# A change to a kernel

A Trainium2 kernel in raw Bass. Each change is traced through the code before it is run; then its result is given, and at the end why.

## The inputs

From the reference program:

~~~python
kernel_name = 'mk_sandwich_d2_jaxref_r8_4fbc19'
~~~

The reference program's inputs, by name, type and shape:

~~~text
L0_attn_hidden_states: float32 [1, 2048, 256]
L0_attn_Wq: float32 [256, 256]
L0_attn_bq: float32 [256]
L0_attn_Wk: float32 [256, 256]
L0_attn_bk: float32 [256]
L0_attn_Wv: float32 [256, 256]
L0_attn_bv: float32 [256]
L0_ffn_router_w: float32 [8, 256]
L0_ffn_gate_up_proj: float32 [8, 256, 1024]
L0_ffn_down_proj: float32 [8, 512, 256]
L0_ffn_shared_gate_w: float32 [256, 512]
L0_ffn_shared_up_w: float32 [256, 512]
L0_ffn_shared_down_w: float32 [512, 256]
L1_attn_in_proj_w: float32 [2112, 256]
L1_attn_conv1d_weight: float32 [1536, 1, 4]
L1_attn_conv1d_bias: float32 [1536]
L1_attn_z_bias: float32 [512]
L1_attn_D: float32 [64]
L1_attn_out_proj_w: float32 [256, 512]
L1_ffn_gate_W_packed: int32 [2048, 128]
L1_ffn_gate_scales: float32 [2048, 8]
L1_ffn_up_W_packed: int32 [2048, 128]
L1_ffn_up_scales: float32 [2048, 8]
L1_ffn_down_W_packed: int32 [256, 1024]
L1_ffn_down_scales: float32 [256, 64]
~~~

## The kernel

This version passes the check below. Parts that the changes do not touch are left out, as marked.

~~~python
import concourse.bass as bass
import numpy as np
from concourse import mybir
from contextlib import ExitStack
F32 = mybir.dt.float32
BF16 = mybir.dt.bfloat16
I32 = mybir.dt.int32
U32 = mybir.dt.uint32
I16 = mybir.dt.int16
ALU = mybir.AluOpType
ACT = mybir.ActivationFunctionType
AX = mybir.AxisListType
P = 128
T = 2048
NT = T // P
H = 256
CT = H // P
EPS = 1e-5
NH, HD = 16, 16
HG = 4
NG = NH // HG
HALF = 64
TP = T + 2 * HALF
SLOTS = 64
VW = 32
SUM = HD
COMBOS = [(0, 0), (0, 1), (0, 2), (1, 0), (1, 1), (2, 0)]
KS = len(COMBOS) * HD
PADROW = KS
KMAX, KALL = KS + 1, P
# ... lines 31 to 37 left out
        self.sem, self.n = sem, 0
# ... lines 39 to 44 left out
def residual_and_stats(nc, g, y, first, name, out=None, source=None, routed=False, counted=False):
    with ExitStack() as ctx:
        sem = lambda n: nc.alloc_semaphore(f"{name}_{n}")
        sb = lambda n, s, d=F32: ctx.enter_context(nc.sbuf_tensor(f"{name}_{n}", s, d))
        stats = g.stats
        mv = sb("mv", [P, NT, 2])
        ve = sb("ve", [P, NT])
        sd = sb("sd", [P, NT])
# ... lines 53 to 55 left out
        QT = NT // 4
# ... lines 57 to 62 left out
        with nc.Block() as block:
# ... lines 64 to 134 left out
            def _(act):
                if not first:
                    act.wait_ge(y_var, 1)
                    act.activation(sd[:, :], ve[:, :], ACT.Sqrt).then_inc(y_sd, 1)
                    act.wait_ge(y_scale, 1)
                    with act.Fori(0, NT // 4) as b:
                        for u in range(4):
                            t = b * 4 + u
                            act.activation(y[:, t, :], y[:, t, :], ACT.Identity, bias=shift[:, bass.ds(t, 1)],
                                           scale=g.rstd[:, bass.ds(t, 1)]).then_inc(y_norm, 1)
                if out is None:
# ... lines 146 to 152 stand in the diff
            k2 = g.kst.bitcast(F32)
            n = 0
            for r0, r1, e, cols, value in ((PADROW, KALL, slice(0, 2), (0, TP), ONES),
                                           (PADROW, KMAX, 0, (0, TP), 0.0),
                                           (0, PADROW, slice(0, 2), (0, HALF), 0.0),
                                           (0, PADROW, slice(0, 2), (HALF + T, TP), 0.0)):
                dve.memset(k2[r0:r1, e, :, cols[0] // 2:cols[1] // 2], value).then_inc(rows, 1)
                n += 1
                dve.wait_ge(rows, n)
            dve.wait_ge(made, 4)
            for cols in ((0, HALF), (HALF + T, TP)):
                dve.memset(g.kst[PADROW:KMAX, :, :, cols[0]:cols[1]], PAD_SCORE).then_inc(rows, 1)
# ... lines 165 to 167 left out
        def _(pool):
            pool.memset(g.ident[:, :], 0.0).then_inc(zeroed, 1)
            pool.wait_ge(zeroed, 1)
            pool.affine_select(out=g.ident[:, :], in_=g.ident[:, :], compare_op=ALU.not_equal,
                               fill=1.0, base=0, pattern=[[-1, P]],
                               channel_multiplier=1).then_inc(made, 1)
            pool.wait_ge(made, 1)
            pool.tensor_copy(g.identb[:, :], g.ident[:, :]).then_inc(made, 1)
            pool.wait_ge(made, 2)
            pool.memset(g.qst.bitcast(F32)[PADROW:KALL, :, :, :], ONES).then_inc(made, 1)
            pool.wait_ge(made, 3)
            pool.wait_ge(rows, 1)
# ... lines 180 to 187 stand in the diff
    for i in range(4):
        step(i, [k for k in range(3) if k <= i], i % 2)
    with eng.Fori(2, NT // 2) as b:
        for u in range(2):
# ... lines 192 to 197 stand in the diff
        sb = lambda n, s, d=F32: ctx.enter_context(nc.sbuf_tensor(f"proj_{n}", s, d))
        pb = lambda n, s, d=F32: ctx.enter_context(nc.psum_tensor(f"proj_{n}", s, d))
        w = sb("w", [P, 3, CT, H])
# ... lines 201 to 206 stand in the diff
        rest = sb("rest", [P, 2, 2 * CT, P])
        parts = sb("parts", [P, 3, 2 * CT, T], BF16)
        sq = sb("sq", [P, 2, CT, P])
        vrow = sb("vrow", [P, 2, NH, VW])
        qrow = sb("qrow", [P, 2, H])
        zero = sb("zero", [HALF, NH * VW])
        psT = pb("psT", [P, 2, 512])
        psQK = pb("psQK", [P, 2, 2 * CT * P])
# ... lines 215 to 258 stand in the diff
                pool.memset(heads[:, :, :], 1.0).then_inc(preset, 1)
                pool.wait_ge(preset, 1)
                pool.affine_select(out=heads[:, :, :], in_=heads[:, :, :], compare_op=ALU.is_ge, fill=0.0,
                                   base=0, pattern=[[P, CT], [-HD, NH]], channel_multiplier=1).then_inc(preset, 1)
                pool.wait_ge(preset, 2)
                pool.affine_select(out=heads[:, :, :], in_=heads[:, :, :], compare_op=ALU.is_ge, fill=0.0,
                                   base=HD - 1, pattern=[[-P, CT], [HD, NH]], channel_multiplier=-1).then_inc(preset, 1)
                pool.memset(vrow[:, :, :, :], 0.0).then_inc(preset, 1)
# ... lines 267 to 365 stand in the diff
                        mm.then_inc(norm_done, 1)
# ... lines 367 to 373 stand in the diff
        sb = lambda n, s, d=F32: ctx.enter_context(nc.sbuf_tensor(f"pick_{n}", s, d))
        pb = lambda n, s, d=F32: ctx.enter_context(nc.psum_tensor(f"pick_{n}", s, d))
        hrow = sb("hrow", [SLOTS, NH])
        gq = sb("gq", [SLOTS, NH, HD])
# ... lines 378 to 382 left out
        (own, found, turned, hrow_ready, placed, gathered, q_turned, split, stored) = [sem(n) for n in (
            "own", "found", "turned", "hrow_ready", "placed", "gathered", "q_turned", "split", "stored")]
        with nc.Block() as block:
# ... lines 386 to 417 left out
            def _(pe):
                pe.wait_ge(found, 1)
                pe.transpose(psI[:, 0:NH], g.idxf[:, :], g.ident[0:NH, 0:NH]).then_inc(turned, 1)
                pe.wait_ge(gathered, 16 * NH)
                rows = gq[:, :, :].rearrange("s h d -> s (h d)")
                for c in range(CT):
                    mm = pe.transpose(psQ[:, c * SLOTS:(c + 1) * SLOTS], rows[:, c * P:(c + 1) * P],
                                      g.ident[0:SLOTS, 0:SLOTS])
                mm.then_inc(q_turned, 1)
            @block.sync
            def _(sp):
                sp.wait_ge(split, 1)
                for i in range(3):
# ... lines 431 to 440 stand in the diff
def before(n0, i):
    return n0 + (max(i, 0) if isinstance(i, int) else i)
def head_groups(eng, step, lag, each=None):
    with eng.Fori(0, NG // 2) as hp:
        for e in range(2):
            n0 = hp * (2 * NB) + e * NB
            if each is not None:
                each(hp, e, n0)
            for i in range(PRE):
                step(e, n0, i, i, [k for k in range(lag + 1) if k <= i])
            with eng.Fori(PRE // 4, NB // 4) as b:
# ... lines 452 to 455 left out
def local_attention(nc, g):
    with ExitStack() as ctx:
        sem = lambda n: nc.alloc_semaphore(f"loc_{n}")
        sb = lambda n, s, d=F32: ctx.enter_context(nc.sbuf_tensor(f"loc_{n}", s, d))
        pb = lambda n, s, d=F32: ctx.enter_context(nc.psum_tensor(f"loc_{n}", s, d))
        kst = g.kst
        qst = g.qst
# ... lines 463 to 471 left out
        cx = sb("cx", [P, 2, HG, HD])
        psS = pb("psS", [P, 2, HG, 2 * P])
        psX = pb("psX", [P, HG, 2, P])
        psM = pb("psM", [P, HG * P])
        psO = pb("psO", [P, 4 * P])
        (own, preset, scored, maxed, mchain, split, rows_done, rows_copied, x_done, exp_done, pv_done,
         oT_copied, back, den_ready, cx_ready) = [sem(n) for n in (
# ... lines 479 to 485 stand in the diff
        def turned(i, j):
            return psS[:, (j - 1) % 2, 0, 0:P].rearrange("p (h w) -> p h w", w=VW)
        with nc.Block() as block:
            @block.sync
            def _(sp):
                def stacks(e, h0):
                    load_stack(sp, qst[:, e, :, :], kq[:, 0, h0, :, :], 0, T, 0, stacked[e])
                    load_stack(sp, kst[:, e, :, :], kq[:, 1, h0, :, :], 1, T, HALF, stacked[e])
                def next_stacks(hp, e, n0):
# ... lines 495 to 497 left out
                    else:
                        stacks(0, bass.ds(((hp + 1) % (NG // 2)) * (2 * HG), HG))
                    hg[0] = (hp * 2 + e) * HG
                hg = [0]
                def step(e, n0, i, j, live):
                    if 0 in live:
                        sp.wait_ge(pv_done, before(n0, i - 3))
                        sp.dma_start(vt[:, j % VR, :, :],
                                     g.v_dram[bass.ds(i * P, 2 * P), bass.ds(hg[0] * VW, HG * VW)]
                                     .rearrange("(k p) n -> p k n", p=P)).then_inc(v_in[j % VR], 16)
                    if 5 in live:
                        s = (j - 5) % 2
# ... lines 510 to 520 stand in the diff
                me = Tally(own)
                me.mark(pool.memset(zero[:, :], 0.0))
                me.done(pool)
                me.mark(pool.memset(mparts[:, :, :, :], 0.0))
# ... lines 525 to 527 left out
                pool.sem_inc(preset, 1)
                def step(e, n0, i, j, live):
                    s = j % 2
                    pool.wait_ge(maxed, n0 + i + 1)
                    pool.wait_ge(rows_done, before(n0, i - 1))
                    pool.tensor_tensor(mparts[:, s, :, 1], nmax[:, s, :], zero[:, :], ALU.add).then_inc(mchain, 1)
                    pool.wait_ge(mchain, n0 + i + 1)
                    pool.tensor_tensor(mparts[:, s, :, 2], nmax[:, s, :], mparts[:, s, :, 1],
                                       ALU.subtract).then_inc(split, 1)
# ... lines 537 to 561 left out
                def step(e, n0, i, j, live):
                    if 4 in live:
                        s = (j - 4) % 2
                        c = turned(i, j)
                        dve.wait_ge(back, n0 + i - 3)
                        dve.reciprocal(rden[:, s, :], c[:, :, SUM]).then_inc(den_ready, 1)
                        dve.wait_ge(den_ready, n0 + i - 3)
                        dve.wait_ge(cx_out[s], (n0 + i - 4 - s) * 8)
                        dve.tensor_tensor(cx[:, s, :, :], c[:, :, 0:HD],
                                          rden[:, s, :].unsqueeze(2).to_broadcast([P, HG, HD]),
                                          ALU.mult).then_inc(cx_ready, 1)
                    if 0 in live:
                        s = j % 2
                        dve.wait_ge(scored, n0 + i + 1)
                        dve.wait_ge(split, before(n0, i - 1))
                        dve.tensor_reduce(out=nmax[:, s, :], in_=psS[:, s, :, :], axis=AX.X, op=ALU.max,
                                          negate=True).then_inc(maxed, 1)
                    search(i)
                head_groups(dve, step, 4, begin)
            @block.scalar
            def _(act):
                def step(e, n0, i, j, live):
                    if 1 in live:
                        act.wait_ge(rows_done, n0 + i)
                        act.activation(qst[PADROW:KALL, e, :, bass.ds((i - 1) * P, P)],
                                       psM[PADROW:KALL, :].rearrange("p (h n) -> p h n", n=P),
                                       ACT.Copy).then_inc(rows_copied, 1)
                    if 2 in live:
                        s = (j - 2) % 2
                        act.wait_ge(x_done, n0 + i - 1)
                        act.wait_ge(pv_done, before(n0, i - 3))
                        act.activation(probs[:, s, :, :, :], psX[:, :, :, :], ACT.Exp,
                                       scale=HD ** -0.5).then_inc(exp_done, 1)
                    if 3 in live:
                        s = (j - 3) % 2
                        act.wait_ge(pv_done, n0 + i - 2)
                        act.wait_ge(back, before(n0, i - 4))
                        act.activation(oT[:, s, :], psO[:, 0:P], ACT.Copy).then_inc(oT_copied, 1)
                head_groups(act, step, 3)
            @block.tensor
# ... lines 602 to 608 stand in the diff
                        pe.wait_ge(maxed, before(n0, i - 1))
                        pe.wait_ge(cx_ready, before(n0, i - 4))
                        for h in range(HG):
                            mm = pe.matmul(psS[:, s, h, :], qst[0:KMAX, e, h, bass.ds(i * P, P)],
                                           kst[0:KMAX, e, h, bass.ds(i * P, 2 * P)], start=True, stop=True)
                        mm.then_inc(scored, 1)
                    if 4 in live:
# ... lines 616 to 619 left out
                        pe.transpose(psS[:, (j - 1) % 2, 0, 0:P], oT[:, s, :], g.ident[:, :]).then_inc(back, 1)
# ... lines 621 to 652 left out
def global_attention(nc, g):
    PAIRS = HG // 2
    with ExitStack() as ctx:
        sem = lambda n: nc.alloc_semaphore(f"glo_{n}")
        sb = lambda n, s, d=F32: ctx.enter_context(nc.sbuf_tensor(f"glo_{n}", s, d))
        pb = lambda n, s, d=F32: ctx.enter_context(nc.psum_tensor(f"glo_{n}", s, d))
        kst = g.kst
# ... lines 660 to 679 left out
        turn = sem("turn")
        swapped = [sem(f"swapped{e}") for e in range(2)]
        ends_out = [sem(f"ends_out{e}") for e in range(2)]
        stacked = [sem(f"stacked{e}") for e in range(2)]
        v_in = [sem(f"v_in{e}") for e in range(2)]
        g_in = [sem(f"g_in{e}") for e in range(2)]
        kq = g.qk_dram.rearrange("i (m h d) t -> i m h d t", m=2, d=HD)
        with nc.Block() as block:
# ... lines 688 to 787 left out
            def _(pe):
                pe.wait_ge(preset, 1)
                with pe.Fori(0, NG // 2) as hp:
                    for e in range(2):
# ... lines 792 to 807 left out
                        def rows(s):
# ... lines 809 to 841 left out
NE = 8
FI = 512
FT = FI // P
NS = NT + NE - 1
def mixture(nc, g, router_w, gate_up, down, shared_gate, shared_up, shared_down):
    with ExitStack() as ctx:
        sem = lambda n: nc.alloc_semaphore(f"moe_{n}")
        sb = lambda n, s, d=F32: ctx.enter_context(nc.sbuf_tensor(f"moe_{n}", s, d))
# ... lines 850 to 853 left out
        sd = sb("sd", [P, FT, H])
        xnT = sb("xnT", [P, CT, T])
# ... lines 856 to 861 left out
def router(nc, g, router_w, gate_up, down, shared_gate, shared_up, shared_down, wgu, wd, sg, su, sd, xnT, xr,
           logits, experts_in, shared_in, zeros_out):
    with ExitStack() as ctx:
        sem = lambda n: nc.alloc_semaphore(f"rt_{n}")
        sb = lambda n, s, d=F32: ctx.enter_context(nc.sbuf_tensor(f"rt_{n}", s, d))
        pb = lambda n, s, d=F32: ctx.enter_context(nc.psum_tensor(f"rt_{n}", s, d))
        rw = sb("rw", [P, CT, NE])
        rows = sb("rows", [NE, H])
        xT = sb("xT", [P, 2, CT, P])
        xn = sb("xn", [P, 2, H])
# ... lines 872 to 876 left out
        psT = [pb(f"psT{u}", [P, 512]) for u in range(2)]
# ... lines 878 to 906 left out
                def step(i, live, u):
                    if 0 in live:
                        dve.wait_ge(turned, tiles(i - 1))
                        dve.tensor_scalar(xn[:, u, :], g.x[:, i, :], g.mean[:, bass.ds(i, 1)],
                                          g.rstd[:, bass.ds(i, 1)], ALU.subtract, ALU.mult).then_inc(normed, 1)
                    if 2 in live:
                        dve.wait_ge(logit_done, i - 1)
                        dve.tensor_copy(logits[:, i - 2, :], psL[u][:, 0:NE]).then_inc(logit_ready, 1)
# ... lines 915 to 931 left out
                def step(i, live, u):
                    if 0 in live:
                        act.wait_ge(turned, i + 1)
                        act.wait_ge(logit_done, tiles(i - 1))
                        act.activation(xT[:, u, :, :].rearrange("p c n -> p (c n)"), psT[u][:, 0:H],
                                       ACT.Copy).then_inc(xT_ready, 1)
                        act.activation(xnT[:, :, bass.ds(i * P, P)],
                                       psT[u][:, 0:H].rearrange("p (c n) -> p c n", n=P), ACT.Copy).then_inc(all_T, 1)
# ... lines 940 to 950 left out
                def step(i, live, u):
                    if 0 in live:
                        pe.wait_ge(normed, i + 1)
                        pe.wait_ge(all_T, tiles(i - 1))
                        for c in range(CT):
                            mm = pe.transpose(psT[u][:, c * P:(c + 1) * P], xn[:, u, c * P:(c + 1) * P],
                                              g.ident[:, :])
                        mm.then_inc(turned, 1)
                    if 1 in live:
                        t, v = i - 1, 1 - u
                        pe.wait_ge(xT_ready, t + 1)
                        pe.wait_ge(logit_ready, tiles(t - 1))
                        for c in range(CT):
                            mm = pe.matmul(psL[v][:, 0:NE], xT[:, v, c, :], rw[:, c, :],
                                           start=(c == 0), stop=(c == CT - 1))
                        mm.then_inc(logit_done, 1)
                pipelined(pe, step)
def experts(nc, g, wgu, wd, sg, su, sd, xnT, xr, logits, experts_in, shared_in, zeros_out):
    with ExitStack() as ctx:
        sem = lambda n: nc.alloc_semaphore(f"ex_{n}")
        sb = lambda n, s, d=F32: ctx.enter_context(nc.sbuf_tensor(f"ex_{n}", s, d))
        pb = lambda n, s, d=F32: ctx.enter_context(nc.psum_tensor(f"ex_{n}", s, d))
# ... lines 973 to 981 left out
        tiles = sb("tiles", [P, NE])
# ... lines 983 to 1019 left out
        with nc.Block() as block:
# ... lines 1021 to 1048 left out
                def step(s, u, live):
                    if 0 in live:
                        if not isinstance(s, int) or s >= 2:
                            sp.wait_ge(xs_turned, s - 1)
                        sp.dma_start(xs[:, u, :], g.xr_dram[bass.ds(s * P, P), :]).then_inc(xs_in[u], 16)
                    if 4 in live:
                        sp.wait_ge(ys_ready, s - 3)
                        sp.dma_start(g.yr_dram[bass.ds((s - 4) * P, P), :], ys[:, u, :]).then_inc(ys_out[u], 16)
# ... lines 1057 to 1118 left out
                def step(s, u, live):
                    if 1 in live:
                        v = 1 - u
                        dve.wait_ge(rsilu, s)
                        if not isinstance(s, int) or s >= 3:
                            dve.wait_ge(hid_turned, s - 2)
                        dve.tensor_tensor(hid[:, v, :], silur[:, v, :], banks[2 * v + 1][:, :],
                                          ALU.mult).then_inc(hid_ready, 1)
                    if 3 in live:
                        v = 1 - u
                        dve.wait_ge(yr_done, s - 2)
                        if not isinstance(s, int) or s >= 5:
                            dve.wait_ge(ys_out[v], (s - 3 - v) * 8)
                        dve.tensor_copy(ys[:, v, :], banks[6][:, 0:H]).then_inc(ys_ready, 1)
# ... lines 1133 to 1166 left out
            def _(pe):
# ... lines 1168 to 1171 left out
                for t in range(NT - 1):
                    rest = NT - 1 - t
# ... lines 1174 to 1248 left out
HT = T // 2
# ... lines 1250 to 1252 left out
def project_state(nc, g, xc, z, alog, in_w, conv_w, conv_b, z_bias):
    ET = CONV_T + XT
    with ExitStack() as ctx:
        sem = lambda n: nc.alloc_semaphore(f"ps_{n}")
        sb = lambda n, s, d=F32: ctx.enter_context(nc.sbuf_tensor(f"ps_{n}", s, d))
        pb = lambda n, s, d=F32: ctx.enter_context(nc.psum_tensor(f"ps_{n}", s, d))
        xnT = flat(g.y[:, :, :]).rearrange("p (c n) -> p c n", c=CT)
        xn = sb("xn", [P, 2, H])
# ... lines 1261 to 1272 left out
        NQ = T // 512
        with nc.Block() as block:
            @block.sync
            def _(sp):
                sp.dma_start(cw[:, :, :], conv_w.rearrange("(m p) a k -> p m (a k)", p=P)).then_inc(const_in, 16)
                sp.dma_start(cb[:, :], conv_b.rearrange("(m p) -> p m", p=P),
                             allow_slow_non_contiguous=True).then_inc(const_in, 16)
# ... lines 1280 to 1424 left out
def decays(nc, g, alog, decT, D):
    with ExitStack() as ctx:
        sem = lambda n: nc.alloc_semaphore(f"dc_{n}")
        sb = lambda n, s, d=F32: ctx.enter_context(nc.sbuf_tensor(f"dc_{n}", s, d))
        pb = lambda n, s, d=F32: ctx.enter_context(nc.psum_tensor(f"dc_{n}", s, d))
# ... lines 1430 to 1437 left out
        parts = sb("parts", [P, 3, HT], BF16)
# ... lines 1439 to 1526 left out
def scan(nc, g, xc, z, decT):
    KD = 3 + 3 * GV
    with ExitStack() as ctx:
        sem = lambda n: nc.alloc_semaphore(f"sc_{n}")
        sb = lambda n, s, d=F32: ctx.enter_context(nc.sbuf_tensor(f"sc_{n}", s, d))
        pb = lambda n, s, d=F32: ctx.enter_context(nc.psum_tensor(f"sc_{n}", s, d))
        QW, WINDOW = 96, (0, 24, 40, 64)
# ... lines 1534 to 1561 left out
        x_in = [sem(f"x_in{u}") for u in range(2)]
# ... lines 1563 to 1565 left out
        zeroed = sem("zeroed")
        turn = sem("turn")
# ... lines 1568 to 1575 left out
        with nc.Block() as block:
            @block.sync
            def _(sp):
                def load_x(c, u):
                    cols = bass.ds(c * P, P)
                    sp.dma_start(xr[:, u, :, :], xc[:, 0:XT, cols]).then_inc(x_in[u], 16)
                    sp.dma_start(Br[:, :, :], xc[:, XT:2 * XT, cols]).then_inc(b_in, 16)
                def load_bz(c):
                    cols = bass.ds(c * P, P)
# ... lines 1585 to 1830 left out
def project_out(nc, g, z, out_w):
    with ExitStack() as ctx:
        sem = lambda n: nc.alloc_semaphore(f"po_{n}")
        sb = lambda n, s, d=F32: ctx.enter_context(nc.sbuf_tensor(f"po_{n}", s, d))
        pb = lambda n, s, d=F32: ctx.enter_context(nc.psum_tensor(f"po_{n}", s, d))
# ... lines 1836 to 1840 left out
        w_in, x_in, turned, w_ready, y_done, y_copied, y_stats = [sem(n) for n in (
# ... lines 1842 to 1900 left out
MLP = 2048
MT = MLP // P
BLK = 32
def unpack(nc, g, w1T, w2T, mats):
    CODES = MLP * H // 2 // P
    with ExitStack() as ctx:
        sem = lambda n: nc.alloc_semaphore(f"up_{n}")
        sb = lambda n, s, d=F32: ctx.enter_context(nc.sbuf_tensor(f"up_{n}", s, d))
        pb = lambda n, s, d=F32: ctx.enter_context(nc.psum_tensor(f"up_{n}", s, d))
        codes = sb("codes", [P, 3, CODES], I32)
        scales = sb("scales", [P, 3, 2 * CODES // BLK])
# ... lines 1912 to 1919 left out
        (bits, magf_ready, sign_ready, chain, magf_used, sign_used, low, high, turned, evac) = [sem(n) for n in (
            "bits", "magf_ready", "sign_ready", "chain", "magf_used", "sign_used", "low", "high", "turned",
            "evac")]
# ... lines 1923 to 1931 left out
        with nc.Block() as block:
# ... lines 1933 to 1976 left out
            def turns():
                for m in range(3):
                    for n in range(NTURN):
                        if m < 2:
                            cols = [((2 * n + i) * H + c * P) for c in range(CT) for i in range(2)]
                            out = w1T[:, m, :, 2 * n * P:(2 * n + 2) * P]
                        else:
                            cols = [(c * MLP + (2 * n + i) * P) for i in range(2) for c in range(CT)]
# ... lines 1985 to 2014 left out
def feed_forward(nc, g, w1T, w2T):
    with ExitStack() as ctx:
        sem = lambda n: nc.alloc_semaphore(f"ff_{n}")
        sb = lambda n, s, d=F32: ctx.enter_context(nc.sbuf_tensor(f"ff_{n}", s, d))
        pb = lambda n, s, d=F32: ctx.enter_context(nc.psum_tensor(f"ff_{n}", s, d))
        xn = sb("xn", [P, 2, H])
# ... lines 2021 to 2029 left out
        normed, turned, xT_ready, gu_done, gelu_ready, h_ready, h_turned, hT_ready, d_done, y_ready = [
            sem(n) for n in ("normed", "turned", "xT_ready", "gu_done", "gelu_ready", "h_ready", "h_turned",
                             "hT_ready", "d_done", "y_ready")]
# ... lines 2033 to 2055 left out
                def step(t, n, j, live):
                    if 0 in live:
                        s = j % 2
                        dve.wait_ge(gelu_ready, n + 1)
                        if not isinstance(n, int) or n >= 2:
                            dve.wait_ge(h_turned, n - 1)
                        dve.tensor_tensor(hid[:, s, :], gelu[:, s, :], U[s][:, :], ALU.mult).then_inc(h_ready, 1)
                    if j % 4 == 2 and (not isinstance(n, int) or n >= 4):
                        rows_stats(t - 1)
# ... lines 2065 to 2074 left out
                def step(t, n, j, live):
                    if 0 in live:
                        s = j % 2
                        act.wait_ge(gu_done, n + 1)
                        if not isinstance(n, int) or n >= 2:
                            act.wait_ge(h_ready, n - 1)
                        act.activation(gelu[:, s, :], G[s][:, :], ACT.Gelu_apprx_tanh).then_inc(gelu_ready, 1)
                    if 1 in live:
                        s = (j - 1) % 2
                        act.wait_ge(h_turned, n)
                        if not isinstance(n, int) or n >= 3:
                            act.wait_ge(d_done, n - 2)
                        act.activation(hidT[:, s, :, :].rearrange("p k n -> p (k n)"), TH[s][:, :],
                                       ACT.Copy).then_inc(hT_ready, 1)
                    if 2 in live and j % 4 == 1:
                        act.wait_ge(d_done, n - 1)
                        act.activation(g.y[:, t - 1, :], O[:, 0:H], ACT.Copy).then_inc(y_ready, 1)
# ... lines 2092 to 2142 left out
def build_program(nc, hidden, Wq, bq, Wk, bk, Wv, bv, router_w, gate_up, down, shared_gate, shared_up, shared_down,
# ... lines 2144 to 2146 left out
    g.q_dram, g.v_dram = dram("q", (T, H)), dram("v", (TP, NH * VW))
    g.qk_dram, g.gq_dram = dram("qk", (3, 2 * H, T), BF16), dram("gq", (3, H, SLOTS), BF16)
# ... lines 2149 to 2151 left out
    with ExitStack() as ctx:
        sb = lambda n, s, d=F32: ctx.enter_context(nc.sbuf_tensor(n, s, d))
        g.x, g.y = sb("x", [P, NT, H]), sb("y", [P, NT, H])
        g.ident, g.identb = sb("ident", [P, P]), sb("identb", [P, P], BF16)
        g.mean, g.rstd = sb("mean", [P, NT]), sb("rstd", [P, NT])
        g.slot = sb("slot", [P, NT], U32)
        g.stats = sb("stats", [P, NT, 6])
        with nc.cleanup_on_exit(), ExitStack() as att:
            g.kst = att.enter_context(nc.sbuf_tensor("kst", [KALL, 2, HG, TP], BF16))
            g.qst = att.enter_context(nc.sbuf_tensor("qst", [KALL, 2, HG, T], BF16))
# ... lines 2162 to 2169 stand in the diff
            global_attention(nc, g)
        with nc.cleanup_on_exit():
            residual_and_stats(nc, g, g.y, False, "ln1", source=g.c_dram)
            mixture(nc, g, router_w, gate_up, down, shared_gate, shared_up, shared_down)
        with nc.cleanup_on_exit():
            residual_and_stats(nc, g, g.y, False, "ln2", routed=True)
            state_space(nc, g, in_w, conv_w, conv_b, z_bias, D, out_w)
        with nc.cleanup_on_exit():
            residual_and_stats(nc, g, g.y, False, "ln3", counted=True)
            mlp4(nc, g, gate4, gate4_s, up4, up4_s, down4, down4_s)
            residual_and_stats(nc, g, g.y, False, "ln4", out, counted=True)
# ... lines 2181 to 2200 left out
~~~

## The check

Each version is built for the chip and then run in the instruction-level simulator with its race detector on. The run must end, and the outputs must be finite and agree with the reference within bounds. A version can fail by a data race, a semaphore race, a deadlock, NaN or inf, wrong values, a read of memory that it has not written, or a refusal by the build. The simulator fills memory that was never written with NaN and refuses most reads of bytes that still belong to an earlier tile.

## Change 1, to the kernel above

~~~diff
--- before.py
+++ after.py
@@ -146,7 +146,7 @@
                     act.wait_ge(x_var, 1)
                     act.activation(sd[:, :], ve[:, :], ACT.Sqrt).then_inc(x_sd, 1)
 def constants(nc, g, hidden):
-    zeroed, made, loaded, rows = [nc.alloc_semaphore(f"const_{n}") for n in ("zeroed", "made", "loaded", "rows")]
+    zeroed, made, rows = [nc.alloc_semaphore(f"const_{n}") for n in ("zeroed", "made", "rows")]
     with nc.Block() as block:
         @block.vector
         def _(dve):
@@ -180,8 +180,11 @@
             pool.memset(g.kst.bitcast(F32)[PADROW:KMAX, 1, :, :], 0.0).then_inc(made, 1)
         @block.sync
         def _(sp):
-            sp.dma_start(g.x[:, :, :], hidden.rearrange("a (t p) c -> p (a t) c", p=P)).then_inc(loaded, 16)
-            sp.wait_ge(loaded, 16)
+            QT = NT // 4
+            for q in range(4):
+                sp.dma_start(g.x[:, q * QT:(q + 1) * QT, :],
+                             hidden.rearrange("a (t p) c -> p (a t) c", p=P)[:, q * QT:(q + 1) * QT, :]
+                             ).then_inc(g.x_in[q], 16)
 def tiles(n):
     return max(n, 0) if isinstance(n, int) else n
 def pipelined(eng, step):
@@ -192,6 +195,13 @@
             step(b * 2 + u, [0, 1, 2], u)
     for i in range(NT, NT + 2):
         step(i, list(range(i - NT + 1, 3)), i - NT)
+def load_stack(sp, dst, source, which, width, cols, sem):
+    for c, combo in enumerate(COMBOS):
+        sp.dma_start(dst[c * HD:(c + 1) * HD, :, cols:cols + width],
+                     source[combo[which], :, :, :].rearrange("h d n -> d h n")).then_inc(sem, 16)
+NQ = 4
+QT = NT // NQ
+FIRST_STACKS = NQ * 2 * len(COMBOS) * 16
 def project(nc, g, Wq, bq, Wk, bk, Wv, bv):
     with ExitStack() as ctx:
         sem = lambda n: nc.alloc_semaphore(f"proj_{n}")
@@ -201,6 +211,9 @@
         bqk = sb("bqk", [P, 2 * CT])
         bvb = sb("bvb", [P, H])
         heads = sb("heads", [P, CT, NH])
+        mv = sb("mv", [P, NT, 2])
+        ve = sb("ve", [P, NT])
+        sd = sb("sd", [P, NT])
         xn = sb("xn", [P, 2, H])
         xnT = sb("xnT", [P, 2, CT, P])
         qkf = sb("qkf", [P, 2, 2 * CT, P])
@@ -215,44 +228,55 @@
         psV = pb("psV", [P, 2, 512])
         psRN = pb("psRN", [P, 2, 512])
         psR, psN = psRN[:, :, 0:H], psRN[0:NH, :, H:H + P]
-        (loaded, preset, normed, turned, xT_ready, qk_done, v_done, qk_ready, part1, rest1, part2,
+        (loaded, biases, preset, normed, turned, xT_ready, qk_done, v_done, qk_ready, part1, rest1, part2,
          part3, squared, norm_done, norms_copied, v_ready, qT_done, q_ready, zeroed) = [sem(n) for n in (
-             "loaded", "preset", "normed", "turned", "xT_ready", "qk_done", "v_done", "qk_ready",
+             "loaded", "biases", "preset", "normed", "turned", "xT_ready", "qk_done", "v_done", "qk_ready",
              "part1", "rest1", "part2", "part3", "squared", "norm_done", "norms_copied", "v_ready",
              "qT_done", "q_ready", "zeroed")]
-        parts_out = sem("parts_out")
+        stats_ready, aggregated, spread_ready, sd_ready, scale_ready = [sem(n) for n in (
+            "stats_ready", "aggregated", "spread_ready", "sd_ready", "scale_ready")]
+        parts_out = [sem(f"parts_out{q}") for q in range(NQ)]
         v_out = [sem(f"v_out{u}") for u in range(2)]
         q_out = [sem(f"q_out{u}") for u in range(2)]
         pads_out = sem("pads_out")
-        NLOAD = 3 + 2 + 1
+        kq = g.qk_dram.rearrange("i (m h d) t -> i m h d t", m=2, d=HD)
+        QW = QT * P
         with nc.Block() as block:
             @block.sync
             def _(sp):
+                def first_stacks(q):
+                    cols = slice(q * QW, (q + 1) * QW)
+                    sp.wait_ge(parts_out[q], 16 * 3 * QT // 2)
+                    load_stack(sp, g.qst[:, 0, :, :], kq[:, 0, 0:HG, :, cols], 0, QW, q * QW, g.stacked[0])
+                    load_stack(sp, g.kst[:, 0, :, :], kq[:, 1, 0:HG, :, cols], 1, QW, HALF + q * QW, g.stacked[0])
                 for i, m in enumerate((Wq, Wk, Wv)):
                     sp.dma_start(w[:, i, :, :], m.rearrange("(c p) n -> p c n", p=P)).then_inc(loaded, 16)
                 for i, m in enumerate((bq, bk)):
                     sp.dma_start(bqk[:, CT * i:CT * (i + 1)], m.rearrange("(c p) -> p c", p=P),
-                                 allow_slow_non_contiguous=True).then_inc(loaded, 16)
-                sp.dma_start(bvb[:, :], bv.rearrange("(a n) -> a n", a=1).to_broadcast([P, H])).then_inc(loaded, 16)
+                                 allow_slow_non_contiguous=True).then_inc(biases, 16)
+                sp.dma_start(bvb[:, :], bv.rearrange("(a n) -> a n", a=1).to_broadcast([P, H])).then_inc(biases, 16)
                 sp.wait_ge(zeroed, 1)
                 sp.dma_start(g.v_dram[0:HALF, :], zero[:, :]).then_inc(pads_out, 16)
                 sp.dma_start(g.v_dram[HALF + T:TP, :], zero[:, :]).then_inc(pads_out, 16)
-                with sp.Fori(0, NT // 2) as b:
-                    for u in range(2):
-                        t = 2 * b + u
-                        sp.wait_ge(q_ready, t + 1)
-                        sp.dma_start(g.q_dram[bass.ds(t * P, P), :], qrow[:, u, :]).then_inc(q_out[u], 16)
-                        sp.wait_ge(v_ready, t + 1)
-                        sp.dma_start(g.v_dram[bass.ds(t * P + HALF, P), :],
-                                     vrow[:, u, :, :].rearrange("p h w -> p (h w)")).then_inc(v_out[u], 16)
-                    sp.wait_ge(part3, 2 * b + 2)
-                    for i in range(3):
-                        sp.dma_start(
-                            g.qk_dram[i, :, bass.ds(b * 2 * P, 2 * P)].rearrange("(m p) n -> p m n", p=P),
-                            parts[:, i, :, bass.ds(b * 2 * P, 2 * P)]).then_inc(parts_out, 16)
+                for t in range(NT):
+                    u = t % 2
+                    sp.wait_ge(q_ready, t + 1)
+                    sp.dma_start(g.q_dram[t * P:(t + 1) * P, :], qrow[:, u, :]).then_inc(q_out[u], 16)
+                    sp.wait_ge(v_ready, t + 1)
+                    sp.dma_start(g.v_dram[t * P + HALF:(t + 1) * P + HALF, :],
+                                 vrow[:, u, :, :].rearrange("p h w -> p (h w)")).then_inc(v_out[u], 16)
+                    if u:
+                        b = t // 2
+                        sp.wait_ge(part3, t + 1)
+                        for i in range(3):
+                            sp.dma_start(
+                                g.qk_dram[i, :, b * 2 * P:(b + 1) * 2 * P].rearrange("(m p) n -> p m n", p=P),
+                                parts[:, i, :, b * 2 * P:(b + 1) * 2 * P]).then_inc(parts_out[t // QT], 16)
+                    if t % QT == 1 and t >= QT:
+                        first_stacks(t // QT - 1)
+                first_stacks(NQ - 1)
                 for s in (*q_out, *v_out):
                     sp.wait_ge(s, 16 * NT // 2)
-                sp.wait_ge(parts_out, 16 * 3 * NT // 2)
                 sp.wait_ge(pads_out, 32)
             @block.gpsimd
             def _(pool):
@@ -267,99 +291,147 @@
                 pool.wait_ge(preset, 4)
                 pool.memset(vrow[:, :, :, SUM:SUM + 1], 1.0).then_inc(preset, 1)
                 pool.memset(zero[:, :], 0.0).then_inc(zeroed, 1)
-                with pool.Fori(0, NT // 2) as b:
-                    for u in range(2):
-                        t = 2 * b + u
-                        pool.wait_ge(qk_ready, t + 1)
-                        pool.wait_ge(part1, t + 1)
-                        pool.wait_ge(part2, 2 * b)
-                        pool.wait_ge(part3, 2 * b)
-                        pool.tensor_tensor(rest[:, u, :, :], qkf[:, u, :, :],
-                                           parts[:, 0, :, bass.ds(t * P, P)], ALU.subtract).then_inc(rest1, 1)
-                        pool.wait_ge(part2, t + 1)
-                        pool.wait_ge(rest1, t + 1)
-                        pool.tensor_tensor(parts[:, 2, :, bass.ds(t * P, P)], rest[:, u, :, :],
-                                           parts[:, 1, :, bass.ds(t * P, P)], ALU.subtract).then_inc(part3, 1)
+                for t in range(NT):
+                    u, cols = t % 2, slice(t * P, (t + 1) * P)
+                    pool.wait_ge(qk_ready, t + 1)
+                    pool.wait_ge(part1, t + 1)
+                    if t >= 2:
+                        pool.wait_ge(part2, t - 1)
+                        pool.wait_ge(part3, t - 1)
+                    pool.tensor_tensor(rest[:, u, :, :], qkf[:, u, :, :],
+                                       parts[:, 0, :, cols], ALU.subtract).then_inc(rest1, 1)
+                    pool.wait_ge(part2, t + 1)
+                    pool.wait_ge(rest1, t + 1)
+                    pool.tensor_tensor(parts[:, 2, :, cols], rest[:, u, :, :],
+                                       parts[:, 1, :, cols], ALU.subtract).then_inc(part3, 1)
             @block.vector
             def _(dve):
-                dve.wait_ge(loaded, 16 * NLOAD)
+                def statistics(q):
+                    dve.wait_ge(stats_ready, (q + 1) * QT)
+                    for t in range(q * QT, (q + 1) * QT):
+                        dve.bn_aggr(mv[:, t, :], g.stats[:, t, :]).then_inc(aggregated, 1)
+                    dve.wait_ge(aggregated, (q + 1) * QT)
+                    tt = slice(q * QT, (q + 1) * QT)
+                    dve.tensor_scalar(ve[:, tt], mv[:, tt, 1], EPS, None, ALU.add).then_inc(spread_ready, 1)
+                def scales(q):
+                    tt = slice(q * QT, (q + 1) * QT)
+                    dve.wait_ge(sd_ready, q + 1)
+                    dve.reciprocal(g.rstd[:, tt], sd[:, tt]).then_inc(scale_ready, 1)
+                    dve.wait_ge(scale_ready, q + 1)
+                def stats_of(t):
+                    if t % QT == 0:
+                        dve.wait_ge(g.x_in[t // QT], 16)
+                    dve.bn_stats(g.stats[:, t, :], g.x[:, t, :]).then_inc(stats_ready, 1)
+                def norm(t):
+                    if t % QT == 0:
+                        scales(t // QT)
+                    if t >= 2:
+                        dve.wait_ge(turned, t - 1)
+                    dve.tensor_scalar(xn[:, t % 2, :], g.x[:, t, :], mv[:, t, 0:1], g.rstd[:, t:t + 1],
+                                      ALU.subtract, ALU.mult).then_inc(normed, 1)
+                for t in range(QT):
+                    stats_of(t)
+                statistics(0)
+                norm(0)
+                norm(1)
+                dve.wait_ge(biases, 48)
                 dve.wait_ge(preset, 5)
-                def step(i, live, u):
-                    if 0 in live:
-                        dve.wait_ge(turned, tiles(i - 1))
-                        dve.tensor_scalar(xn[:, u, :], g.x[:, i, :], g.mean[:, bass.ds(i, 1)],
-                                          g.rstd[:, bass.ds(i, 1)], ALU.subtract,
-                                          ALU.mult).then_inc(normed, 1)
-                    if 1 in live:
-                        t, v = i - 1, 1 - u
+                for i in range(1, NT + 2):
+                    if i - 1 < NT:
+                        t, v = i - 1, (i - 1) % 2
                         dve.wait_ge(qk_done, t + 1)
-                        dve.wait_ge(squared, tiles(t - 1))
-                        dve.wait_ge(rest1, tiles(t - 1))
-                        dve.wait_ge(qT_done, tiles(t - 1))
+                        if t >= 2:
+                            dve.wait_ge(squared, t - 1)
+                            dve.wait_ge(rest1, t - 1)
+                            dve.wait_ge(qT_done, t - 1)
                         dve.tensor_tensor(
                             qkf[:, v, :, :], psQK[:, v, :].rearrange("p (m n) -> p m n", n=P),
                             bqk[:, :].unsqueeze(2).to_broadcast([P, 2 * CT, P]), ALU.add).then_inc(qk_ready, 1)
+                    if i + 1 < NT:
+                        norm(i + 1)
+                    if i - 1 < NT:
                         dve.wait_ge(v_done, t + 1)
-                        dve.wait_ge(v_out[v], tiles(t - v) * 8)
+                        if t >= 2:
+                            dve.wait_ge(v_out[v], (t // 2) * 16)
                         dve.tensor_tensor(
                             vrow[:, v, :, 0:HD], psV[:, v, 0:H].rearrange("p (h d) -> p h d", d=HD),
                             bvb[:, :].rearrange("p (h d) -> p h d", d=HD), ALU.add).then_inc(v_ready, 1)
-                    if 2 in live:
-                        t = i - 2
+                    if i - 1 + QT < NT:
+                        stats_of(i - 1 + QT)
+                        if i % QT == 0:
+                            statistics(i // QT)
+                    if i >= 2:
+                        t, u = i - 2, i % 2
                         dve.wait_ge(qT_done, t + 1)
-                        dve.wait_ge(q_out[u], tiles(t - u) * 8)
+                        if t >= 2:
+                            dve.wait_ge(q_out[u], (t // 2) * 16)
                         dve.tensor_copy(qrow[:, u, :], psR[:, u, :]).then_inc(q_ready, 1)
-                        dve.tensor_copy(g.norms[:, bass.ds(t * P, P)], psN[:, u, :]).then_inc(norms_copied, 1)
-                pipelined(dve, step)
+                        dve.tensor_copy(g.norms[:, t * P:(t + 1) * P], psN[:, u, :]).then_inc(norms_copied, 1)
             @block.scalar
             def _(act):
-                def step(i, live, u):
-                    if 0 in live:
+                def deviations(q):
+                    tt = slice(q * QT, (q + 1) * QT)
+                    act.wait_ge(spread_ready, q + 1)
+                    act.activation(sd[:, tt], ve[:, tt], ACT.Sqrt).then_inc(sd_ready, 1)
+                deviations(0)
+                for i in range(NT + 1):
+                    if i < NT:
                         act.wait_ge(turned, i + 1)
-                        act.wait_ge(v_done, tiles(i - 1))
-                        act.activation(xnT[:, u, :, :].rearrange("p c n -> p (c n)"), psT[:, u, 0:H],
+                        if i >= 2:
+                            act.wait_ge(v_done, i - 1)
+                        act.activation(xnT[:, i % 2, :, :].rearrange("p c n -> p (c n)"), psT[:, i % 2, 0:H],
                                        ACT.Copy).then_inc(xT_ready, 1)
-                    if 1 in live:
-                        t, v = i - 1, 1 - u
+                    if i >= 1:
+                        t, v = i - 1, (i - 1) % 2
+                        cols = slice(t * P, (t + 1) * P)
                         act.wait_ge(qk_ready, t + 1)
-                        act.activation(parts[:, 0, :, bass.ds(t * P, P)], qkf[:, v, :, :], ACT.Copy).then_inc(part1, 1)
-                        act.wait_ge(norm_done, tiles(t - 1))
+                        act.activation(parts[:, 0, :, cols], qkf[:, v, :, :], ACT.Copy).then_inc(part1, 1)
+                        if t >= 2:
+                            act.wait_ge(norm_done, t - 1)
                         act.activation(sq[:, v, :, :], qkf[:, v, 0:CT, :], ACT.Square).then_inc(squared, 1)
                         act.wait_ge(rest1, t + 1)
-                        act.activation(parts[:, 1, :, bass.ds(t * P, P)], rest[:, v, :, :], ACT.Copy).then_inc(part2, 1)
-                pipelined(act, step)
+                        act.activation(parts[:, 1, :, cols], rest[:, v, :, :], ACT.Copy).then_inc(part2, 1)
+                        if i % QT == 0 and i // QT < NQ:
+                            deviations(i // QT)
             @block.tensor
             def _(pe):
-                pe.wait_ge(loaded, 16 * NLOAD)
+                def turn(t):
+                    pe.wait_ge(normed, t + 1)
+                    if t >= 2:
+                        pe.wait_ge(xT_ready, t - 1)
+                    for c in range(CT):
+                        mm = pe.transpose(psT[:, t % 2, c * P:(c + 1) * P], xn[:, t % 2, c * P:(c + 1) * P],
+                                          g.ident[:, :])
+                    mm.then_inc(turned, 1)
+                turn(0)
+                pe.wait_ge(loaded, 48)
                 pe.wait_ge(preset, 5)
-                def step(i, live, u):
-                    if 0 in live:
-                        pe.wait_ge(normed, i + 1)
-                        pe.wait_ge(xT_ready, tiles(i - 1))
-                        for c in range(CT):
-                            mm = pe.transpose(psT[:, u, c * P:(c + 1) * P], xn[:, u, c * P:(c + 1) * P],
-                                              g.ident[:, :])
-                        mm.then_inc(turned, 1)
-                    if 1 in live:
-                        t, v = i - 1, 1 - u
+                for i in range(NT + 1):
+                    if i < NT:
+                        t, v = i, i % 2
                         pe.wait_ge(xT_ready, t + 1)
-                        pe.wait_ge(qk_ready, tiles(t - 1))
+                        if t >= 2:
+                            pe.wait_ge(qk_ready, t - 1)
                         for m in range(2 * CT):
                             for c in range(CT):
                                 mm = pe.matmul(psQK[:, v, m * P:(m + 1) * P],
                                                w[:, m // CT, c, (m % CT) * P:(m % CT + 1) * P],
                                                xnT[:, v, c, :], start=(c == 0), stop=(c == CT - 1))
                         mm.then_inc(qk_done, 1)
-                        pe.wait_ge(v_ready, tiles(t - 1))
+                        if t >= 2:
+                            pe.wait_ge(v_ready, t - 1)
                         for c in range(CT):
                             mm = pe.matmul(psV[:, v, 0:H], xnT[:, v, c, :], w[:, 2, c, :],
                                            start=(c == 0), stop=(c == CT - 1))
                         mm.then_inc(v_done, 1)
-                    if 2 in live:
-                        t = i - 2
+                    if i + 1 < NT:
+                        turn(i + 1)
+                    if i >= 1:
+                        t, u = i - 1, (i - 1) % 2
                         pe.wait_ge(squared, t + 1)
-                        pe.wait_ge(norms_copied, tiles(t - 1))
-                        pe.wait_ge(q_ready, tiles(t - 1))
+                        if t >= 2:
+                            pe.wait_ge(norms_copied, t - 1)
+                            pe.wait_ge(q_ready, t - 1)
                         for c in range(CT):
                             mm = pe.matmul(psN[:, u, :], heads[:, c, :], sq[:, u, c, :],
                                            start=(c == 0), stop=(c == CT - 1))
@@ -367,7 +439,6 @@
                         for c in range(CT):
                             mm = pe.transpose(psR[:, u, c * P:(c + 1) * P], qkf[:, u, c, :], g.ident[:, :])
                         mm.then_inc(qT_done, 1)
-                pipelined(pe, step)
 def pick_queries(nc, g):
     with ExitStack() as ctx:
         sem = lambda n: nc.alloc_semaphore(f"pick_{n}")
@@ -431,10 +502,6 @@
                     sp.dma_start(g.gq_dram[i, :, :].rearrange("(c p) s -> p c s", p=P),
                                  gp[:, i, :, :]).then_inc(stored, 16)
                 sp.wait_ge(stored, 48)
-def load_stack(sp, dst, source, which, width, cols, sem):
-    for c, combo in enumerate(COMBOS):
-        sp.dma_start(dst[c * HD:(c + 1) * HD, :, cols:cols + width],
-                     source[combo[which], :, :, :].rearrange("h d n -> d h n")).then_inc(sem, 16)
 NB = NT
 PRE = 8
 VR = 4
@@ -479,7 +546,7 @@
              "own", "preset", "scored", "maxed", "mchain", "split", "rows_done", "rows_copied", "x_done",
              "exp_done", "pv_done", "oT_copied", "back", "den_ready", "cx_ready")]
         search_step, search_turn = sem("search_step"), sem("search_turn")
-        stacked = [sem(f"stacked{e}") for e in range(2)]
+        stacked = g.stacked
         v_in = [sem(f"v_in{s}") for s in range(VR)]
         cx_out = [sem(f"cx_out{s}") for s in range(2)]
         kq = g.qk_dram.rearrange("i (m h d) t -> i m h d t", m=2, d=HD)
@@ -510,11 +577,10 @@
                         sp.wait_ge(cx_ready, n0 + i - 4)
                         sp.dma_start(g.c_dram[bass.ds((i - 5) * P, P), bass.ds(hg[0] * HD, HG * HD)],
                                      cx[:, s, :, :].rearrange("p h d -> p (h d)")).then_inc(cx_out[s], 16)
-                stacks(0, slice(0, HG))
                 head_groups(sp, step, 5, next_stacks)
                 for s in cx_out:
                     sp.wait_ge(s, 16 * NG * NB // 2)
-                sp.wait_ge(stacked[0], 16 * 12 * 3)
+                sp.wait_ge(stacked[0], FIRST_STACKS + 16 * 12 * 2)
                 sp.wait_ge(stacked[1], 16 * 12 * 2)
             @block.gpsimd
             def _(pool):
@@ -602,7 +668,7 @@
             def _(pe):
                 pe.wait_ge(preset, 1)
                 def arrived(hp, e, n0):
-                    pe.wait_ge(stacked[e], hp * (12 * 16) + 12 * 16)
+                    pe.wait_ge(stacked[e], hp * (12 * 16) + (12 * 16 if e else FIRST_STACKS))
                 def step(e, n0, i, j, live):
                     if 0 in live:
                         s = j % 2
@@ -2162,8 +2228,9 @@
             g.norms = att.enter_context(nc.sbuf_tensor("norms", [NH, T], F32))
             g.idxf = att.enter_context(nc.sbuf_tensor("idxf", [NH, SLOTS], F32))
             g.places = att.enter_context(nc.sbuf_tensor("places", [SLOTS, NH], U32))
+            g.x_in = [nc.alloc_semaphore(f"x_in{q}") for q in range(4)]
+            g.stacked = [nc.alloc_semaphore(f"stacked{e}") for e in range(2)]
             constants(nc, g, hidden)
-            residual_and_stats(nc, g, None, True, "ln0")
             project(nc, g, Wq, bq, Wk, bk, Wv, bv)
             local_attention(nc, g)
             pick_queries(nc, g)
~~~

### Trace

1. The diff, in order.
   - `constants`: the `loaded` semaphore goes. `g.x` is loaded by four DMAs, one quarter each, onto `g.x_in[q]`, with no wait there.
   - `load_stack` moves up. New `NQ = 4`, `QT = NT // NQ` and `FIRST_STACKS`.
   - `project`, allocations: new SBUF `mv`, `ve`, `sd`; new semaphores `biases`, `stats_ready`, `aggregated`, `spread_ready`, `sd_ready`, `scale_ready`; `parts_out` becomes a list of four.
   - `project`, sync: weights on `loaded`, biases on `biases`; an unrolled tile loop; `first_stacks(q)` writes `qst[:, 0]` and `kst[:, 0]`.
   - `project`, gpsimd, vector, scalar and tensor: unrolled loops. The ln0 statistics are folded into the vector and scalar queues.
   - `local_attention`: `stacked` is shared, the first `stacks(0, ...)` goes, and the waits use `FIRST_STACKS`.
   - `build_program`: allocates `x_in` and `stacked`; the ln0 `residual_and_stats` call goes.

2. Sizes. `T = 2048`, `P = 128`, so `NT = 16`, `QT = 4`, `QW = 512`. `FIRST_STACKS = 4 * 2 * 6 * 16 = 768`. The new SBUF is `mv` 128 bytes, `ve` 64 and `sd` 64 per partition, so the growth is small.

3. The load of `g.x`. Each `x_in[q]` receives one increment of 16. In `stats_of(t)`, `if t % QT == 0: dve.wait_ge(g.x_in[t // QT], 16)` covers t = 0, 4, 8, 12. `norm(t)` reads `g.x` on the same queue, after the corresponding `stats_of(t)`: statistics run three or more tiles ahead. The full 16 means that all the data has landed, and each semaphore has a single DMA. The removed `sp.wait_ge(loaded, 16)` is thereby replaced for this reader.

4. Weights and biases. `loaded` gets three DMAs, 48, and the tensor queue waits for 48. `biases` gets two plus one DMAs, 48, and the vector queue waits for 48 before `bqk` or `bvb` is read. `heads` and `vrow` are covered by `preset` 5 on both queues. These counts match.

5. Vector prologue. `stats_of(0..3)` brings `stats_ready` to 4. `statistics(0)` waits for 4, `bn_aggr` brings `aggregated` to 4, that is waited for, and `ve[:, 0:4]` is written with `spread_ready` = 1. The scalar queue's `deviations(0)` waits for `spread_ready` 1 and makes `sd_ready` = 1. `norm(0)` calls `scales(0)`, which waits for `sd_ready` 1, writes `rstd[:, 0:4]` and waits for `scale_ready` 1. Same-engine read-after-write goes through semaphores here, as the Trainium skill's VectorE page requires. `norm(1)` has no extra wait. `normed` = 2.

6. The first loop trips on the vector queue:
   - i = 1: t = 0. `qk_done` 1, `qkf`; `norm(2)` waits for `turned` 1; `v_done` 1, `vrow`; `stats_of(4)` waits for `x_in[1]`, `stats_ready` = 5. `i % QT` is 1, so no `statistics`.
   - i = 2: t = 1. `norm(3)` waits for `turned` 2; `stats_of(5)`, `stats_ready` = 6; then the `qrow` copy of tile 0, waiting for `qT_done` 1.
   - i = 3: t = 2. After `qk_done` 3, `squared` 1, `rest1` 1 and `qT_done` 1, it writes `qkf` and `qk_ready` = 3. Then `if i + 1 < NT: norm(i + 1)` is `norm(4)`.

7. Question: are the statistics of quarter 1 ready at `norm(4)`? `4 % QT == 0`, so `scales(1)` runs first, with `dve.wait_ge(sd_ready, 2)`. The only increment of `sd_ready` is in `deviations(q)`, and `deviations(1)` waits for `spread_ready` 2. The only increment of `spread_ready` is in `statistics(q)`. `statistics(1)` is issued by `if i % QT == 0: statistics(i // QT)`, which first holds at i = 4, and within a trip it also stands below `norm(i + 1)`. The vector queue at i = 3 is thus waiting for a value that depends on `statistics(1)`, which it issues itself one trip later.

8. Could another path raise `sd_ready`? The prologue calls only `statistics(0)`, and the scalar queue calls `deviations(0)` before its loop, then `deviations(i // QT)` at i = 4, 8, 12. At i = 4 the scalar queue also needs `qk_ready` 4, which the vector queue would give at its own i = 4. So `sd_ready` stays at 1 on every schedule. VectorE is an in-order queue, and the Trainium skill's TensorE page calls it strict FIFO, so the later `statistics(1)` cannot pass the blocked wait. Nor would an off-by-one in the reading of tile 7 save it: `stats_of(7)` is itself issued at i = 4, after `norm(5)`.

9. Do the other engines reach trip 3 at all? Tensor: `turn(0)`, then i = 0 matmuls on tile 0, `turn(1)`; i = 1 matmuls on tile 1, `turn(2)` needs `normed` 3, given at the vector's i = 1; i = 2 matmuls on tile 2 give `qk_done` 3, `turn(3)` needs `normed` 4, given at i = 2. Its norms of tiles 0 and 1 need `squared` 1 and 2, which the scalar queue gives after `qk_ready`. Tensor i = 3 then needs `qk_ready` 2 and completes its matmuls; `turn(4)` waits for `normed` 5 and stops. Gpsimd stops at `qk_ready` 4; sync stops at `q_ready` 3 or before. Every queue is stopped.

10. Races before the stop. `xn` slots are guarded by `turned`, `psT` by `xT_ready`, `psQK` by `qk_ready`, and `qkf` by `squared`, `rest1` and `qT_done`, while the scalar's `part1` precedes `squared` in order. `rest` in gpsimd waits for `part2` and `part3` at `t - 1`. `psR` and `psN` of one slot share a bank, and the tensor waits for both `norms_copied` and `q_ready`. No unordered pair appears in tiles 0 to 2.

11. The rest, briefly. `parts_out[q]` gets 2 pairs × 3 DMAs × 16 = 96 = `16 * 3 * QT // 2`. `first_stacks` would run at t = 5, 9, 13 and the end. `stacked[0]` would reach 768, and local waits of 768 and 960 and the final 768 + 384 agree with the two reloads. Those places are sound but the run does not reach them.

12. Weighing. The circular wait between vector `scales(1)` and scalar `deviations(1)` is certain and comes in the fourth tile of `project`, before any output. No build rule or earlier race was found. The forecast is a deadlock, with the vector queue held at `sd_ready` ≥ 2.

Verdict before the run: it deadlocks (chance of passing: 3 in 100).

### Result

The version deadlocked.

~~~text
DeadlockException: Deadlock detected!
simulate(): machine quiescent with 6 timeline(s) still parked — deadlock:
  Core 0: DVE waits for ACT, ACT waits for PE, PE waits for DVE.
  The program has branches, so an instruction said to be still to come may never run.
  Core 0: DVE is stuck at I-444 (Reciprocal, kernel.py:319): proj_sd_ready (Sem132) is 1 and must be >= 2. ACT I-715 (Activation, kernel.py:375) would add 1, but comes 5 instructions after I-706, where ACT is stuck; 2 more instructions would add to it.
  Core 0: ACT is stuck at I-706 (EventSemaphore, just before kernel.py:382): proj_turned (Sem113) is 4 and must be >= 5. PE I-904 (Matmult, kernel.py:403) would add 1, but comes 2 instructions after I-902, where PE is stuck; 11 more instructions would add to it.
  Core 0: PE is stuck at I-902 (EventSemaphore, just before kernel.py:403): proj_normed (Sem112) is 4 and must be >= 5. DVE I-447 (TensorScalarPtr, kernel.py:330) would add 1, but comes 2 instructions after I-444, where DVE is stuck; 11 more instructions would add to it.
  Core 0: SP is stuck at I-116 (DMACopy, kernel.py:264): proj_q_ready (Sem127) is 1 and must be >= 2. DVE I-453 (TensorCopy, kernel.py:368) would add 1, but comes 6 instructions after I-444, where DVE is stuck; 14 more instructions would add to it.
  Core 0: PL is stuck at I-297 (EventSemaphore, just before kernel.py:301): proj_qk_ready (Sem117) is 3 and must be >= 4. DVE I-459 (TensorTensor, kernel.py:347) would add 1, but comes 10 instructions after I-444, where DVE is stuck; 12 more instructions would add to it.
~~~

## Trying a fix

Step 7 found it: DVE at I-444 is `scales(1)` with `proj_sd_ready` 1 of 2. ACT lacks `proj_turned` 5, PE lacks `proj_normed` 5. Statistics must end by vector trip 2, and `deviations(1)` must precede scalar trip 4's `turned` wait, likewise for later quarters.

~~~diff
--- before.py
+++ after.py
@@ -335,4 +335,6 @@
                 norm(0)
                 norm(1)
+                stats_of(QT)
+                stats_of(QT + 1)
                 dve.wait_ge(biases, 48)
                 dve.wait_ge(preset, 5)
@@ -357,8 +359,8 @@
                             vrow[:, v, :, 0:HD], psV[:, v, 0:H].rearrange("p (h d) -> p h d", d=HD),
                             bvb[:, :].rearrange("p (h d) -> p h d", d=HD), ALU.add).then_inc(v_ready, 1)
-                    if i - 1 + QT < NT:
-                        stats_of(i - 1 + QT)
-                        if i % QT == 0:
-                            statistics(i // QT)
+                    if i + 1 + QT < NT:
+                        stats_of(i + 1 + QT)
+                        if i % QT == QT - 2:
+                            statistics(i // QT + 1)
                     if i >= 2:
                         t, u = i - 2, i % 2
@@ -392,6 +394,6 @@
                         act.wait_ge(rest1, t + 1)
                         act.activation(parts[:, 1, :, cols], rest[:, v, :, :], ACT.Copy).then_inc(part2, 1)
-                        if i % QT == 0 and i // QT < NQ:
-                            deviations(i // QT)
+                        if i % QT == QT - 1 and i // QT + 1 < NQ:
+                            deviations(i // QT + 1)
             @block.tensor
             def _(pe):
~~~

Vector trips 2, 6 and 10 now issue `statistics(1)` to `statistics(3)`, with `stats_ready` exactly 8, 12 and 16. Scalar trips 3, 7 and 11 issue the matching `deviations`; they need only `qk_ready` 3, 7 and 11, given just before `norm(4)`, `norm(8)` and `norm(12)`. So the cycle opens. The remaining risk is code the run never reached: `first_stacks`, the shared `stacked` counts, and DMAs still in flight when the `project` block ends. Chance of passing: 87 in 100.

The patched version passed the check.

The run confirms that the two moves cure the cycle, with no fault showing behind it; not run on a chip. "Statistics must end by vector trip 2" is too strong: trip 3 above `norm(4)` would serve. "they need only `qk_ready` 3, 7 and 11" omits `spread_ready`, `rest1`, `turned`, `v_done` and `norm_done`. Given up: `stats_of(QT)` puts the `x_in[1]` wait before tile 0's `qkf` work. No run tested a hunk alone.

## Why change 1 failed

An in-order queue cannot wait for a value whose producer depends on its own later instructions. The rule comes from the code's waits plus the Trainium skill's statement that the VectorE and ScalarE queues are strict FIFO. The same waits would hang a chip (not run). In the earlier kernel the separate ln0 pass, called before `project`, stood in place of this interleaving.

The trace in hindsight. Step 7 decided it, and step 8 closed the other sources of `sd_ready`. Step 7 follows the `spread_ready` cycle. The message prints another: DVE waits for `sd_ready` 2, ACT for `turned` 5 and PE for `normed` 5. Step 9 has only the last of these links, and no step names ACT's `turned` 5 wait, behind which `deviations(1)` stands.

Step 3 is false in "statistics run three or more tiles ahead": when `norm(i + 1)` is issued inside the loop of the failing version, the last `stats_of` is that of tile i + 2 at the latest, so at most one tile ahead. The order it closes still holds. Step 9's "sync stops at `q_ready` 3 or before" is loose; the value waited for is 2.

Step 11's agreement of the final `stacked[0]` count rests partly on left-out lines of `next_stacks`; the patched version ran through those places and passed. Step 12 places the stop "in the fourth tile", which is a miscount: it is at `norm(4)`, the fifth tile, in vector trip i = 3.

To carry over. When a batched statistics pass is folded into a software-pipelined loop, check for each group boundary that every producer of the group's scale, on every queue, is issued ahead of the waits that depend on it: on the queue that prefetches `norm`, before that `norm`, and on the other queues, before any wait that this `norm` must release.
